# A change to a kernel

A Trainium2 kernel in Tile for eight cores. Each change is traced through the code before it is run; then its result is given, and at the end why.

## The inputs

From the reference program:

~~~python
kernel_name = 'mk_seq_preln_d1_jaxref_r8_267e6a'
~~~

The reference program's inputs, by name, type and shape, before any split over the cores:

~~~text
L0_attn_x: bfloat16 [32, 256, 128]
L0_attn_Wz: bfloat16 [128, 128]
L0_attn_bz: bfloat16 [128]
L0_attn_Wh: bfloat16 [128, 128]
L0_attn_bh: bfloat16 [128]
L0_ffn_ln_g: bfloat16 [128]
L0_ffn_ln_b: bfloat16 [128]
L0_ffn_abel_w: bfloat16 [128, 128]
L0_ffn_abel_b: bfloat16 [128]
L0_ffn_gate_w_moe: bfloat16 [128, 8]
L0_ffn_gate_b_moe: bfloat16 [8]
L0_ffn_w1: bfloat16 [8, 128, 512]
L0_ffn_b1: bfloat16 [8, 512]
L0_ffn_w2: bfloat16 [8, 512, 128]
L0_ffn_b2: bfloat16 [8, 128]
L0_ffn_gens: bfloat16 [3, 128, 128]
L0_ffn_mix_w: bfloat16 [256, 1]
L0_ffn_mix_b: bfloat16 [1]
~~~

## The kernel

This version passes the check below.

~~~python
import concourse.bass as bass
import concourse.tile as tile
from concourse import mybir
from concourse.replica_groups import get_cc_xor_peer_info
F32 = mybir.dt.float32
BF16 = mybir.dt.bfloat16
U32 = mybir.dt.uint32
AF = mybir.ActivationFunctionType
OP = mybir.AluOpType
EPS = 1e-5
NB = 4
DEG = 13
K0 = 3
C = 64
def input_shard_spec():
    return {"L0_attn_x": (("core_a", "core_b", "hbm"), None, None)}
class Plan:
    def __init__(self, slots, ready, free):
        self.ops, self.writer, self.slots = [], {}, slots
        self.ready, self.free = ready, free
    def op(self, eng, dur, fn, r=(), w=(), pr=0, alloc=None, rel=None, lat=0.0):
        deps = []
        for k in r:
            deps.append(self.writer[k] if k in self.writer else float(self.ready[k]))
        o = dict(eng=eng, dur=dur, fn=fn, deps=deps, pr=(pr, len(self.ops)), alloc=alloc, rel=rel, lat=lat)
        self.ops.append(o)
        for k in w:
            self.writer[k] = o
        return o
    def order(self):
        free = dict(self.free)
        slots = {k: [0.0] * n for k, n in self.slots.items()}
        todo, done = list(self.ops), []
        while todo:
            best = None
            cand = {}
            for o in todo:
                if "rt" not in o:
                    if any(isinstance(d, dict) and "end" not in d for d in o["deps"]):
                        continue
                    o["rt"] = max([0.0] + [d if isinstance(d, float) else
                                           d["end"] + d["lat"] + (0.06 if d["eng"] == o["eng"] else 0.11) for d in o["deps"]])
                if o["alloc"] and not slots[o["alloc"]]:
                    continue
                t = max(o["rt"], free[o["eng"]], min(slots[o["alloc"]]) if o["alloc"] else 0.0)
                cand.setdefault(o["eng"], []).append((t, o))
                if best is None or t < best:
                    best = t
            assert best is not None, "no operation can start"
            eng = next(e for e, c in cand.items() if min(t for t, _ in c) == best)
            o = min((o for t, o in cand[eng] if t <= best + 0.03), key=lambda o: o["pr"])
            t = max(best, o["rt"])
            o["start"], o["end"] = t, t + o["dur"]
            free[eng] = o["end"]
            if o["alloc"]:
                slots[o["alloc"]].remove(min(slots[o["alloc"]]))
            if o["rel"]:
                slots[o["rel"]].append(o["end"] + 0.1)
            todo.remove(o)
            done.append(o)
        return sorted(done, key=lambda o: o["start"])
def kernel(tc, ins, outs):
    nc = tc.nc
    ins = {k: v[:] for k, v in ins.items()}
    out = outs[0][:]
    x_in = ins["L0_attn_x"]
    with (
        tc.sbuf_pool(name="const", bufs=1) as cp,
        tc.sbuf_pool(name="work", bufs=2) as wp,
        tc.tile_pool(name="scratch", bufs=1, space=bass.MemoryType.DRAM) as dp,
        tc.psum_pool(name="psf", bufs=1) as psf,
        tc.psum_pool(name="psh", bufs=2) as psh,
        tc.psum_pool(name="psy", bufs=2) as psy,
        tc.manual_schedule(),
    ):
        nc.scalar.preload_act_table_set("gelu_and_others")
        xt = [cp.tile([128, 2, 128], BF16, name=f"x{b}") for b in range(NB)]
        xv = [x_in[b].rearrange("(p j) d -> p j d", j=2) for b in range(NB)]
        wzr = cp.tile([128, 128], BF16, name="wzr")
        whr = cp.tile([128, 128], BF16, name="whr")
        gens = cp.tile([128, 3, 128], BF16, name="gens")
        awg = cp.tile([128, 136], BF16, name="awg")
        bzr = cp.tile([1, 128], BF16, name="bzr")
        bias = cp.tile([128, 264], BF16, name="bias")
        rows = cp.tile([5, 128], BF16, name="rows")
        b1r = cp.tile([8, 512], BF16, name="b1r")
        hmb = cp.tile([128, 1], BF16, name="hmb")
        b2z = cp.tile([128, 2, 128], BF16, name="b2z")
        w1 = [cp.tile([128, 4, 512], BF16, name=f"w1_{q}") for q in range(2)]
        w2 = [cp.tile([128, 4, 4, 128], BF16, name=f"w2_{q}") for q in range(2)]
        ones_f = cp.tile([128, 128], F32, name="ones_f")
        ident = cp.tile([128, 128], BF16, name="ident")
        mhalf = cp.tile([128, 4], F32, name="mhalf")
        ones = cp.tile([128, 128], BF16, name="ones")
        half = cp.tile([128, 256], BF16, name="half")
        kw = [cp.tile([128, 128], BF16, name=f"kw{h}") for h in range(2)]
        umat = cp.tile([128, 128], BF16, name="umat")
        iota8 = cp.tile([128, 8], F32, name="iota8")
        iotac = cp.tile([128, C], BF16, name="iotac")
        sidx = cp.tile([128, 1], F32, name="sidx")
        bh = cp.tile([128, 264], BF16, name="bh")
        for b in range(NB):
            nc.sync.dma_start(out=xt[b][:], in_=xv[b])
        nc.scalar.dma_start(out=wzr[:], in_=ins["L0_attn_Wz"][:, :])
        nc.scalar.dma_start(out=whr[:], in_=ins["L0_attn_Wh"][:, :])
        nc.scalar.dma_start(out=gens[:], in_=ins["L0_ffn_gens"].rearrange("g i j -> i g j"))
        nc.vector.memset(ones_f[:], 1.0)
        nc.vector.memset(half[:], 0.5)
        nc.gpsimd.affine_select(out=ident[:], in_=ones_f[:], pattern=[[-1, 128]], base=0,
                                channel_multiplier=1, compare_op=OP.is_equal, fill=0.0)
        nc.vector.memset(mhalf[:], -0.5)
        nc.vector.memset(bias[:], 0.0)
        nc.gpsimd.dma_start(out=bzr[:], in_=ins["L0_attn_bz"].unsqueeze(0))
        nc.gpsimd.dma_start(out=bias[0:1, 0:128], in_=ins["L0_attn_bh"].unsqueeze(0))
        nc.sync.dma_start(out=rows[0:1, :], in_=ins["L0_ffn_ln_g"].unsqueeze(0))
        nc.sync.dma_start(out=rows[1:2, :], in_=ins["L0_ffn_ln_b"].unsqueeze(0))
        nc.sync.dma_start(out=rows[2:4, :], in_=ins["L0_ffn_mix_w"].rearrange("(a p) o -> a (p o)", a=2))
        nc.sync.dma_start(out=rows[4:5, :], in_=ins["L0_ffn_abel_b"].unsqueeze(0))
        nc.sync.dma_start(out=awg[:, 0:128], in_=ins["L0_ffn_abel_w"][:, :])
        nc.sync.dma_start(out=awg[:, 128:136], in_=ins["L0_ffn_gate_w_moe"][:, :])
        nc.sync.dma_start(out=bias[0:1, 128:256], in_=ins["L0_ffn_abel_b"].unsqueeze(0))
        nc.sync.dma_start(out=bias[0:1, 256:264], in_=ins["L0_ffn_gate_b_moe"].unsqueeze(0))
        nc.sync.dma_start(out=b1r[:], in_=ins["L0_ffn_b1"][:, :])
        for q in range(2):
            nc.sync.dma_start(out=w1[q][:], in_=ins["L0_ffn_w1"][4 * q:4 * q + 4].rearrange("e d f -> d e f"))
            nc.sync.dma_start(out=w2[q][:], in_=ins["L0_ffn_w2"][4 * q:4 * q + 4].rearrange("e (p c) d -> p e c d", c=4))
        warm = psh.tile([128, 512], F32, tag="h", name="warm")
        for i in range(12):
            nc.tensor.matmul(warm[:, 0:256], half[:, 0:128], half[:], start=True, stop=True)
        for h in range(2):
            nc.vector.memset(kw[h][:], 0.0)
        nc.vector.memset(b2z[:], 0.0)
        nc.vector.memset(ones[:], 1.0)
        for hj in range(2):
            for pr in range(2):
                r0 = 64 * hj + 32 * pr + 8
                nc.sync.dma_start(out=b2z[r0:r0 + 8, pr, :], in_=ins["L0_ffn_b2"][:, :])
        nc.sync.dma_start(out=hmb[:], in_=ins["L0_ffn_mix_b"].unsqueeze(0).to_broadcast([128, 1]))
        ready = dict(x0=2.1, x1=2.85, x2=3.55, x3=4.6, wz=2.65, wh=3.35, gens=4.5, bz=3.55, bh=4.6, rows=5.7, awg=6.4,
                     bias=7.5, b1r=8.2, w1_0=9.7, w2_0=11.3, w1_1=12.8, w2_1=14.4, b2z=15.0, hmb=15.1, ident=1.6, const=1.0)
        eng0 = dict(DVE=2.05, ACT=3.4, Pool=3.0, PE=3.2, SP=14.0)
        K = Plan(dict(t0=1, z0=1, t1=1, z1=1, h=2, y=2, hh=4), ready, eng0)
        D = {}
        V, S, G, T = nc.vector, nc.scalar, nc.gpsimd, nc.tensor
        def pe(cols, n=1):
            return (max(cols, 50) / 1.95 + 6 * n) / 1000.0
        wT = cp.tile([128, 2, 128], BF16, name="wT")
        cols = cp.tile([128, 8], F32, name="cols")
        b1c = cp.tile([128, 4, 8], F32, name="b1c")
        hmf = cp.tile([128, 1], F32, name="hmf")
        m2c = cp.tile([128, 1], BF16, name="m2c")
        NI = cp.tile([128, 129], BF16, name="NI")
        def f():
            D["wps"] = psf.tile([128, 2, 128], BF16, tag="z1", name="wps")
            T.transpose(D["wps"][:, 0, :], wzr[:], ident[:])
            T.transpose(D["wps"][:, 1, :], whr[:], ident[:])
        K.op("PE", pe(256, 2), f, r=["wz", "wh", "ident"], w=["wps"], pr=0, alloc="z1")
        K.op("ACT", 0.158, lambda: S.activation(wT[:, 0, :], D["wps"][:, 0, :], AF.Copy), r=["wps"], w=["wTa"], pr=0)
        K.op("ACT", 0.158, lambda: S.activation(wT[:, 1, :], D["wps"][:, 1, :], AF.Copy, scale=0.5), r=["wps", "wTa"], w=["wT"], pr=0, rel="z1")
        def f():
            D["bzp"] = psf.tile([128, 1], F32, tag="t1", name="bzp")
            T.matmul(D["bzp"][:], bzr[:], half[0:1, 0:1], start=True, stop=True)
        K.op("PE", 0.15, f, r=["bz"], w=["bzp"], pr=0.5, alloc="t1")
        K.op("DVE", 0.07, lambda: V.tensor_copy(out=cols[:, 5:6], in_=D["bzp"][:]), r=["bzp"], w=["hbz"], pr=0.5, rel="t1")
        def f():
            D["cps"] = psf.tile([128, 8], BF16, tag="z0", name="cps")
            T.transpose(D["cps"][:, 0:5], rows[:], ident[0:5, 0:5])
        K.op("PE", 0.15, f, r=["rows", "ident", "tpe0"] if False else ["rows", "ident"], w=["cps"], pr=2.5, alloc="z0")
        K.op("DVE", 0.07, lambda: V.tensor_copy(out=cols[:, 0:5], in_=D["cps"][:, 0:5]), r=["cps"], w=["cols"], pr=2.5, rel="z0")
        K.op("DVE", 0.07, lambda: V.tensor_copy(out=m2c[:], in_=cols[:, 3:4]), r=["cols"], w=["m2c"], pr=9)
        K.op("DVE", 0.07, lambda: V.tensor_copy(out=NI[:, 128:129], in_=cols[:, 2:3]), r=["cols"], w=["NIc"], pr=9)
        K.op("DVE", 0.07, lambda: V.tensor_scalar(out=hmf[:], in0=hmb[:], scalar1=0.5, scalar2=None, op0=OP.mult), r=["hmb"], w=["hmf"], pr=9)
        K.op("Pool", 0.26, lambda: G.tensor_scalar(out=NI[:, 0:128], in0=ident[:], scalar1=-1.0, scalar2=0.0, op0=OP.mult, op1=OP.add),
             r=["ident"], w=["NI"], pr=9)
        def f():
            G.affine_select(out=umat[:], in_=ones_f[:], pattern=[[1, 128]], base=0, channel_multiplier=-1, compare_op=OP.is_ge, fill=0.0)
            G.iota(iota8[:], [[1, 8]], base=0, channel_multiplier=0, allow_small_or_imprecise_dtypes=True)
            G.iota(iotac[:], [[1, C]], base=1, channel_multiplier=0, allow_small_or_imprecise_dtypes=True)
            G.iota(sidx[:], [[0, 1]], base=1, channel_multiplier=1, allow_small_or_imprecise_dtypes=True)
        K.op("Pool", 0.52, f, w=["iota"], pr=3)
        K.op("DVE", 0.07, lambda: V.tensor_scalar(out=sidx[C:128, :], in0=sidx[C:128, :], scalar1=-float(C), scalar2=None, op0=OP.add),
             r=["iota"], w=["sidx"], pr=9)
        def f():
            D["b1p"] = psf.tile([128, 4, 8], BF16, tag="z1", name="b1p")
            b1v = b1r[:].rearrange("e (p c) -> e c p", c=4)
            for c in range(4):
                T.transpose(D["b1p"][:, c, :], b1v[:, c, :], ident[0:8, 0:8])
        K.op("PE", 0.2, f, r=["b1r", "ident"], w=["b1p"], pr=6, alloc="z1")
        K.op("DVE", 0.1, lambda: V.tensor_copy(out=b1c[:], in_=D["b1p"][:]), r=["b1p"], w=["b1c"], pr=5, rel="z1")
        xnT = cp.tile([128, 1024], BF16, name="xnT")
        m8 = [cp.tile([128, 4, 8], F32, name=f"m8_{h}") for h in range(2)]
        ix = [cp.tile([128, 4, 8], U32, name=f"ix_{h}") for h in range(2)]
        xh, abT, base = {}, {}, {}
        def front(b, pr):
            n = lambda k: f"{k}.{b}"
            t_, z_ = f"t{b % 2}", f"z{b % 2}"
            x = xt[b]
            mk = lambda k, s, d: cp.tile(s, d, name=f"{k}{b}")
            st, mv, ve, rs = mk("st", [128, 2, 6], F32), mk("mv", [128, 2, 2], F32), mk("ve", [128, 2], F32), mk("rs", [128, 2], F32)
            xn, x1T = mk("xn", [128, 2, 128], BF16), mk("x1T", [128, 128, 2], BF16)
            th, aa, bb, hs = mk("th", [128, 256], F32), mk("aa", [128, 256], F32), mk("bb", [128, 256], F32), mk("hs", [128, 256], BF16)
            x1, st2, mv2 = mk("x1_", [128, 2, 128], F32), mk("st2_", [128, 2, 6], F32), mk("mv2_", [128, 2, 2], F32)
            v2, r2 = mk("v2_", [128, 4], F32), mk("r2_", [128, 4], F32)
            xh[b], abT[b], base[b] = mk("xh", [128, 2, 128], BF16), mk("abT", [128, 2, 128], BF16), mk("base", [128, 2, 128], F32)
            r1p, mr, bs, ab = mk("r1p", [128, 2], F32), mk("mr", [128, 2], F32), mk("bs", [128, 2, 128], F32), mk("ab", [128, 2, 128], F32)
            op = K.op
            for j in range(2):
                op("DVE", 0.202, lambda j=j: V.bn_stats(out=st[:, j, :], in_=x[:, j, :]), r=[f"x{b}"], w=[n(f"st{j}")], pr=pr)
            for j in range(2):
                op("DVE", 0.075, lambda j=j: V.bn_aggr(out=mv[:, j, :], in_=st[:, j, :]), r=[n(f"st{j}")], w=[n(f"mv{j}")], pr=pr)
            op("DVE", 0.07, lambda: V.tensor_scalar(out=ve[:], in0=mv[:, :, 1], scalar1=EPS, scalar2=None, op0=OP.add),
               r=[n("mv0"), n("mv1")], w=[n("ve")], pr=pr)
            op("Pool", 0.664, lambda: G.tensor_tensor(out=rs[:], in0=ve[:], in1=mhalf[:, 0:2], op=OP.pow), r=[n("ve")], w=[n("rs")], pr=pr)
            for j in range(2):
                op("DVE", 0.223, lambda j=j: V.tensor_scalar(out=xn[:, j, :], in0=x[:, j, :], scalar1=mv[:, j, 0:1], scalar2=rs[:, j:j + 1],
                                                             op0=OP.subtract, op1=OP.mult), r=[n("rs")], w=[n(f"xn{j}")], pr=pr)
            def f():
                D[n("tp")] = psf.tile([128, 2, 128], BF16, tag=t_, name="tp")
                for j in range(2):
                    T.transpose(D[n("tp")][:, j, :], xn[:, j, :], ident[:])
            op("PE", pe(256, 2), f, r=[n("xn0"), n("xn1"), "ident"], w=[n("tp")], pr=pr, alloc=t_)
            op("ACT", 0.264, lambda: S.activation(x1T[:].rearrange("d p j -> d j p"), D[n("tp")][:], AF.Copy), r=[n("tp")], w=[n("x1T")], pr=pr, rel=t_)
            rhs = x1T[:].rearrange("d p j -> d (p j)")
            def f():
                D[n("zh")] = psf.tile([128, 2, 256], F32, tag=z_, name="zh")
                T.matmul(D[n("zh")][:, 0, :], wT[:, 0, :], rhs, start=True, stop=True)
            op("PE", pe(256), f, r=[n("x1T"), "wT"], w=[n("zh0")], pr=pr, alloc=z_)
            def f():
                T.matmul(D[n("zh")][:, 1, :], wT[:, 1, :], rhs, start=True, stop=False)
                T.matmul(D[n("zh")][:, 1, :], bias[:, 0:128], half[:], start=False, stop=True)
            op("PE", pe(512, 2), f, r=[n("zh0"), "bh"], w=[n("zh1")], pr=pr)
            op("ACT", 0.358, lambda: S.activation(th[:], D[n("zh")][:, 0, :], AF.Tanh, bias=cols[:, 5:6], scale=0.5),
               r=[n("zh0"), "hbz", n("zh1")], w=[n("th")], pr=pr)
            op("Pool", 0.363, lambda: G.tensor_scalar(out=aa[:], in0=th[:], scalar1=-0.5, scalar2=0.5 + 1e-8, op0=OP.mult, op1=OP.add),
               r=[n("th")], w=[n("aa")], pr=pr)
            op("DVE", 0.335, lambda: V.scalar_tensor_tensor(out=bb[:], in0=th[:], scalar=1.0, in1=D[n("zh")][:, 1, :], op0=OP.add, op1=OP.mult),
               r=[n("th"), n("zh1")], w=[n("bb")], pr=pr, rel=z_)
            op("DVE", 0.582, lambda: V.tensor_tensor_scan(out=hs[:], data0=aa[:], data1=bb[:], initial=0.0, op0=OP.mult, op1=OP.add),
               r=[n("aa"), n("bb")], w=[n("hs")], pr=pr)
            hv = hs[:].rearrange("e (p j) -> e j p", j=2)
            def f():
                D[n("hp")] = psf.tile([128, 2, 128], F32, tag=t_, name="hp")
                for j in range(2):
                    T.matmul(D[n("hp")][:, j, :], ident[:], x[:, j, :], start=True, stop=False)
                    T.matmul(D[n("hp")][:, j, :], hv[:, j, :], ident[:], start=False, stop=True)
            op("PE", pe(512, 4), f, r=[n("hs")], w=[n("hp")], pr=pr, alloc=t_)
            for j in range(2):
                op("DVE", 0.202, lambda j=j: V.bn_stats(out=st2[:, j, :], in_=D[n("hp")][:, j, :]), r=[n("hp")], w=[n(f"st2{j}")], pr=pr)
            op("ACT", 0.264, lambda: S.activation(x1[:], D[n("hp")][:], AF.Copy), r=[n("hp"), n("st20"), n("st21")], w=[n("x1")], pr=pr, rel=t_)
            for j in range(2):
                op("DVE", 0.075, lambda j=j: V.bn_aggr(out=mv2[:, j, :], in_=st2[:, j, :]), r=[n(f"st2{j}")], w=[n(f"mv2{j}")], pr=pr)
            def f():
                V.tensor_scalar(out=v2[:, 0:2], in0=mv2[:, :, 1], scalar1=1.0 + EPS, scalar2=EPS * EPS, op0=OP.mult, op1=OP.add)
                V.tensor_scalar(out=v2[:, 2:4], in0=mv2[:, :, 1], scalar1=EPS, scalar2=None, op0=OP.add)
            op("DVE", 0.14, f, r=[n("mv20"), n("mv21")], w=[n("v2")], pr=pr)
            op("Pool", 0.983, lambda: G.tensor_tensor(out=r2[:], in0=v2[:], in1=mhalf[:], op=OP.pow), r=[n("v2")], w=[n("r2")], pr=pr)
            for j in range(2):
                op("DVE", 0.256, lambda j=j: V.tensor_scalar(out=xh[b][:, j, :], in0=x1[:, j, :], scalar1=mv2[:, j, 0:1], scalar2=r2[:, j:j + 1],
                                                             op0=OP.subtract, op1=OP.mult), r=[n("r2"), n("x1")], w=[n(f"xh{j}")], pr=pr)
            def f():
                D[n("tp2")] = psf.tile([128, 256], BF16, tag=t_, name="tp2")
                for j in range(2):
                    T.transpose(D[n("tp2")][:, j * 128:(j + 1) * 128], xh[b][:, j, :], ident[:])
            op("PE", pe(256, 2), f, r=[n("xh0"), n("xh1")], w=[n("tp2")], pr=pr, alloc=t_)
            nT = xnT[:, b * 256:(b + 1) * 256]
            op("DVE", 0.319, lambda: V.tensor_scalar(out=nT, in0=D[n("tp2")][:], scalar1=cols[:, 0:1], scalar2=cols[:, 1:2], op0=OP.mult, op1=OP.add),
               r=[n("tp2"), "cols"], w=[n("xnT")], pr=pr, rel=t_)
            def f():
                D[n("ag")] = psf.tile([128, 2, 136], F32, tag=t_, name="ag")
                for j in range(2):
                    T.matmul(D[n("ag")][:, j, :], xnT[:, b * 256 + j * 128: b * 256 + (j + 1) * 128], awg[:], start=True, stop=False)
                    T.matmul(D[n("ag")][:, j, :], ones[:], bias[:, 128:264], start=False, stop=True)
            op("PE", pe(544, 4), f, r=[n("xnT"), "awg", "bias"], w=[n("ag")], pr=pr, alloc=t_)
            def f():
                D[n("at")] = psf.tile([128, 256], F32, tag=z_, name="at")
                T.matmul(D[n("at")][:], awg[:, 0:128], nT, start=True, stop=True)
            op("PE", pe(256), f, r=[n("xnT"), "awg"], w=[n("at")], pr=pr + 0.2, alloc=z_)
            h, q = b // 2, 2 * (b % 2)
            def f():
                for j in range(2):
                    V.max(out=m8[h][:, q + j, :], in_=D[n("ag")][:, j, 128:136])
                for j in range(2):
                    V.max_index(out=ix[h][:, q + j, :], in_max=m8[h][:, q + j, :], in_values=D[n("ag")][:, j, 128:136])
            op("DVE", 0.36, f, r=[n("ag")], w=[n("ix")], pr=pr)
            op("ACT", 0.264, lambda: S.activation(ab[:], D[n("ag")][:, :, 0:128], AF.Gelu), r=[n("ag"), n("ix")], w=[n("ab")], pr=pr + 0.3, rel=t_)
            op("ACT", 0.358, lambda: S.activation(abT[b][:].rearrange("p j d -> p (j d)"), D[n("at")][:], AF.Gelu, bias=cols[:, 4:5]),
               r=[n("at")], w=[n("abT")], pr=pr + 0.3, rel=z_)
            def f():
                G.tensor_scalar(out=r1p[:], in0=r2[:, 2:4], scalar1=1.0, scalar2=1.0, op0=OP.mult, op1=OP.add)
                G.tensor_tensor(out=mr[:], in0=mv2[:, :, 0], in1=r2[:, 2:4], op=OP.mult)
                G.tensor_scalar(out=mr[:], in0=mr[:], scalar1=-1.0, scalar2=0.0, op0=OP.mult, op1=OP.add)
            op("Pool", 0.3, f, r=[n("r2")], w=[n("mr")], pr=pr + 5)
            for j in range(2):
                op("Pool", 0.421, lambda j=j: G.tensor_scalar(out=bs[:, j, :], in0=x1[:, j, :], scalar1=r1p[:, j:j + 1], scalar2=mr[:, j:j + 1],
                                                              op0=OP.mult, op1=OP.add), r=[n("mr"), n("x1")], w=[n(f"bs{j}")], pr=pr + 5)
            op("Pool", 0.679, lambda: G.tensor_tensor(out=base[b][:], in0=bs[:], in1=ab[:], op=OP.add), r=[n("ab"), n("bs0"), n("bs1")], w=[n("base")], pr=pr + 5)
        kd = [dp.tile([128, 128], BF16, name=f"kd{h}") for h in range(2)]
        kb = [cp.tile([128, 2, 1024], BF16, name=f"kb{h}") for h in range(2)]
        keyv = [kw[h][:].rearrange("p (j b q) -> p b j q", j=2, b=2) for h in range(2)]
        kT = [cp.tile([128, 128], BF16, name=f"kT{h}") for h in range(2)]
        def route(h, pr):
            n = lambda k: f"{k}.h{h}"
            mkt = lambda k, s, d: cp.tile(s, d, name=f"{k}h{h}")
            ixf, oh, mk = mkt("ixf", [128, 4, 2], F32), mkt("oh", [128, 4, 2, 8], F32), mkt("mk", [128, 4, 8], BF16)
            dl, tw, ww, ow = mkt("dl", [128, 4], F32), mkt("tw", [128, 4], F32), mkt("ww", [128, 4, 2], F32), mkt("ow", [128, 4, 2, 8], F32)
            op = K.op
            ixs = [f"ix.{2 * h}", f"ix.{2 * h + 1}"]
            op("DVE", 0.075, lambda: V.tensor_copy(out=ixf[:], in_=ix[h][:, :, 0:2]), r=ixs, w=[n("ixf")], pr=pr)
            op("DVE", 0.075, lambda: V.tensor_tensor(out=dl[:], in0=m8[h][:, :, 0], in1=m8[h][:, :, 1], op=OP.subtract), r=ixs, w=[n("dl")], pr=pr)
            op("ACT", 0.097, lambda: S.activation(tw[:], dl[:], AF.Tanh, scale=0.5), r=[n("dl")], w=[n("tw")], pr=pr)
            op("DVE", 0.135, lambda: V.tensor_tensor(out=oh[:], in0=iota8[:].unsqueeze(1).unsqueeze(1).to_broadcast([128, 4, 2, 8]),
                                                     in1=ixf[:].unsqueeze(3).to_broadcast([128, 4, 2, 8]), op=OP.is_equal), r=[n("ixf"), "iota"], w=[n("oh")], pr=pr)
            op("DVE", 0.102, lambda: V.tensor_tensor(out=mk[:], in0=oh[:, :, 0, :], in1=oh[:, :, 1, :], op=OP.add), r=[n("oh")], w=[n("mk")], pr=pr)
            def f():
                D[n("cum")] = psf.tile([128, 4, 8], F32, tag="t0", name="cum")
                T.matmul(D[n("cum")][:].rearrange("p a e -> p (a e)"), umat[:], mk[:].rearrange("p a e -> p (a e)"), start=True, stop=True)
            op("PE", 0.05, f, r=[n("mk"), "iota"], w=[n("cum")], pr=pr, alloc="t0")
            def f():
                V.tensor_scalar(out=ww[:, :, 0], in0=tw[:], scalar1=0.5, scalar2=0.5, op0=OP.mult, op1=OP.add)
                V.tensor_scalar(out=ww[:, :, 1], in0=tw[:], scalar1=-0.5, scalar2=0.5, op0=OP.mult, op1=OP.add)
            op("DVE", 0.142, f, r=[n("tw")], w=[n("ww")], pr=pr + 0.1)
            op("DVE", 0.102, lambda: V.tensor_tensor(out=keyv[h][:, :, :, 0:8], in0=D[n("cum")][:].rearrange("p (b j) e -> p b j e", b=2),
                                                     in1=mk[:].rearrange("p (b j) e -> p b j e", b=2), op=OP.mult), r=[n("cum")], w=[n("key")], pr=pr, rel="t0")
            op("DVE", 0.135, lambda: V.tensor_tensor(out=ow[:], in0=oh[:], in1=ww[:].unsqueeze(3).to_broadcast([128, 4, 2, 8]), op=OP.mult),
               r=[n("ww")], w=[n("ow")], pr=pr + 0.1)
            owv = ow[:].rearrange("p (b j) k e -> p b j k e", b=2)
            op("DVE", 0.102, lambda: V.tensor_tensor(out=keyv[h][:, :, :, 8:16], in0=owv[:, :, :, 0, :], in1=owv[:, :, :, 1, :], op=OP.add),
               r=[n("ow"), n("key")], w=[n("wk")], pr=pr + 0.1)
            def f():
                D[n("kp")] = psf.tile([128, 128], BF16, tag="t1", name="kp")
                T.transpose(D[n("kp")][:], kw[h][:], ident[:])
            op("PE", pe(128), f, r=[n("wk")], w=[n("kp")], pr=pr + 0.2, alloc="t1")
            op("ACT", 0.158, lambda: S.activation(kT[h][:], D[n("kp")][:], AF.Copy), r=[n("kp")], w=[n("kT")], pr=pr + 0.2, rel="t1")
            op("SP", 0.6, lambda: nc.sync.dma_start(out=kd[h][:, :], in_=kT[h][:]), r=[n("kT")], w=[n("kd")], pr=pr, lat=2.0)
            def f():
                for j in range(2):
                    src = kd[h][64 * j:64 * j + 64, :].rearrange("(b q) t -> b q t", b=2)[:, 0:8, :].rearrange("b q t -> b (q t)")
                    nc.sync.dma_start(out=kb[h][64 * j:64 * j + 64], in_=src.unsqueeze(0).to_broadcast([64, 2, 1024]))
            op("SP", 1.2, f, r=[n("kd")], w=[n("kb")], pr=pr, lat=3.0)
        mT = [cp.tile([128, 2, 2, 128], BF16, name=f"mT{h}") for h in range(2)]
        xga = cp.tile([128, 8, 2, 4, C], BF16, name="xga")
        wsl = cp.tile([128, 8, 4], F32, name="wsl")
        ysb = cp.tile([128, 8, 4, 128], BF16, name="ysb")
        def gather(h, pr, act, pool):
            n = lambda k: f"{k}.h{h}"
            D[n("P")] = cp.tile([128, 4, 8, C], BF16, name=f"P{h}")
            P = D[n("P")]
            xg = xga[:, :, h]
            for a in range(4):
                b, j = 2 * h + a // 2, a % 2
                gt = f"z{a % 2}" if h else "h"
                i0 = iotac[:].unsqueeze(1).to_broadcast([128, 8, C])
                i1 = keyv[h][:, a // 2, j, 0:8].unsqueeze(2).to_broadcast([128, 8, C])
                if a in pool:
                    K.op("Pool", 1.15, lambda a=a, i0=i0, i1=i1: G.tensor_tensor(out=P[:, a], in0=i0, in1=i1, op=OP.subtract), r=[n("key")], w=[n(f"Pd{a}")], pr=pr)
                    K.op("DVE", 0.2, lambda a=a: V.tensor_scalar(out=P[:, a].rearrange("p e s -> p (e s)"), in0=P[:, a].rearrange("p e s -> p (e s)"), scalar1=0.0,
                                                                 scalar2=None, op0=OP.is_equal), r=[n(f"Pd{a}")], w=[n(f"P{a}")], pr=pr)
                else:
                    K.op("DVE", 0.602, lambda a=a, i0=i0, i1=i1: V.tensor_tensor(out=P[:, a], in0=i0, in1=i1, op=OP.is_equal), r=[n("key")], w=[n(f"P{a}")], pr=pr)
                def f(a=a, b=b, j=j, gt=gt):
                    D[n(f"gp{a}")] = (psf if h else psh).tile([128, 8, C], F32, tag=gt, name="gp")
                    T.matmul(D[n(f"gp{a}")][:].rearrange("p e s -> p (e s)"), xh[b][:, j, :], P[:, a].rearrange("p e s -> p (e s)"), start=True, stop=True)
                K.op("PE", pe(512), f, r=[n(f"P{a}"), f"xh{j}.{b}"], w=[n(f"gp{a}")], pr=pr, alloc=gt)
                if a in act:
                    K.op("ACT", 0.664, lambda a=a: S.activation(xg[:, :, a, :], D[n(f"gp{a}")][:], AF.Identity, scale=cols[:, 0:1], bias=cols[:, 1:2]),
                         r=[n(f"gp{a}"), "cols"], w=[n(f"xg{a}")], pr=pr, rel=gt)
                else:
                    K.op("DVE", 0.719, lambda a=a: V.tensor_scalar(out=xg[:, :, a, :], in0=D[n(f"gp{a}")][:], scalar1=cols[:, 0:1], scalar2=cols[:, 1:2],
                                                                   op0=OP.mult, op1=OP.add), r=[n(f"gp{a}"), "cols"], w=[n(f"xg{a}")], pr=pr, rel=gt)
            def f():
                D[n("wsp")] = psy.tile([128, 8, 2], F32, tag="y", name="wsp")
                for a in range(4):
                    b, j = a // 2, a % 2
                    for e in range(8):
                        T.matmul(D[n("wsp")][64 * j:64 * j + 64, e, b:b + 1], P[:, a, e, :], keyv[h][:, b, j, 8 + e:9 + e], start=True, stop=True)
            K.op("PE", 1.0, f, r=[n(f"P{a}") for a in range(4)] + [n("wk")], w=[n("wsp")], pr=pr + 0.6, alloc="y")
            K.op("DVE", 0.081, lambda: V.tensor_copy(out=wsl[:, :, 2 * h:2 * h + 2], in_=D[n("wsp")][:]), r=[n("wsp")], w=[n("wsl")], pr=pr + 0.6, rel="y")
        def expert(e, hs, pr):
            n = lambda k: f"{k}.{e}.{hs[0]}"
            nh = len(hs)
            xgs = [f"xg{a}.h{h}" for a in range(4) for h in hs]
            w1v = w1[e // 4][:, e % 4, :].rearrange("d (p c) -> d c p", c=4)
            rhs = xga[:, e, hs[0]:hs[0] + nh].rearrange("p h a s -> p (h a s)")
            w = 256 * nh
            per = 2 // nh
            pairs = [2 * h + b for h in hs for b in range(2)]
            p0 = pairs[0]
            for c0 in range(0, 4, per):
                def f(c0=c0):
                    if c0 == 0:
                        D[n("hh")] = wp.tile([128, 4, 512], BF16, tag="hh", bufs=4, name="hh")
                    hp = D[n(f"hp{c0}")] = psh.tile([128, 512], F32, tag="h", name="hps")
                    for c in range(per):
                        T.matmul(hp[:, c * w:(c + 1) * w], w1v[:, c0 + c, :], rhs, start=True, stop=True)
                K.op("PE", pe(512, per), f, r=xgs + [f"w1_{e // 4}"], w=[n(f"hp{c0}")], pr=pr, alloc="h")
                for c in range(per):
                    K.op("ACT", 0.358 if nh == 1 else 0.571,
                         lambda c=c, c0=c0: S.activation(D[n("hh")][:, c0 + c, 0:w], D[n(f"hp{c0}")][:, c * w:(c + 1) * w], AF.Gelu, bias=b1c[:, c0 + c, e:e + 1]),
                         r=[n(f"hp{c0}"), "b1c"], w=[n(f"hh{c0 + c}")], pr=pr, rel="h" if c == per - 1 else None)
            for i, p in enumerate(pairs):
                def f(i=i, p=p):
                    if i == 0:
                        D[n("yp")] = psy.tile([128, 4, 128], F32, tag="y", name="yp")
                    for c in range(4):
                        T.matmul(D[n("yp")][:, i, :], D[n("hh")][:, c, i * 128:(i + 1) * 128], w2[e // 4][:, e % 4, c, :], start=(c == 0), stop=(c == 3))
                K.op("PE", pe(512, 4), f, r=[n(f"hh{c}") for c in range(4)] + [f"w2_{e // 4}"] + ([n(f"yp{i - 1}")] if i else []),
                     w=[n(f"yp{i}")], pr=pr + 0.015, alloc="y" if i == 0 else None)
            m = len(pairs)
            K.op("DVE", 0.07 + 0.133 * m, lambda: V.tensor_tensor(out=ysb[:, e, p0:p0 + m, :], in0=D[n("yp")][:, 0:m, :],
                                                                  in1=wsl[:, e, p0:p0 + m].unsqueeze(2).to_broadcast([128, m, 128]), op=OP.mult),
                 r=[n(f"yp{m - 1}")] + [f"wsl.h{h}" for h in hs], w=[f"ysb{e}.h{h}" for h in hs], pr=pr, rel="y")
        pt = [cp.tile([128, 2, 8, 128], BF16, name=f"pt{h}") for h in range(2)]
        def scatter(h, order, pr):
            n = lambda k: f"{k}.h{h}"
            tg = ("t0", "t1") if h == 0 else ("z0", "z1")
            K.op("DVE", 0.663, lambda: V.tensor_scalar(out=pt[h][:].rearrange("p b e t -> p (b e t)"), in0=kb[h][:].rearrange("p b f -> p (b f)"), scalar1=sidx[:], scalar2=None,
                                                       op0=OP.is_equal), r=[n("kb"), "sidx"], w=[n("pt")], pr=pr)
            def f():
                D[n("sp")] = [psf.tile([128, 4, 128], F32, tag=tg[0], name="sp0"), None]
            K.op("PE", 0.001, f, r=[f"ysb{order[0]}.h{h}", n("pt"), "b2z", "kT.h0", "kT.h1"] + [f"xg{a}.h1" for a in range(4)], w=[n("spa")], pr=pr, alloc=tg[0])
            def f():
                D[n("sp")][1] = psf.tile([128, 4, 128], F32, tag=tg[1], name="sp1")
                sp = D[n("sp")]
                for b in range(2):
                    for j in range(2):
                        r = slice(64 * j, 64 * j + 64)
                        T.matmul(sp[j][:, b, :], b2z[r, b, :], kT[h][r, :], start=(b == 0), stop=False)
            K.op("PE", 0.3, f, r=[n("spa")], w=[n("s-1")], pr=pr + 0.02, alloc=tg[1])
            for i, e in enumerate(order):
                def f(e=e, i=i):
                    sp = D[n("sp")]
                    for b in range(2):
                        for j in range(2):
                            r = slice(64 * j, 64 * j + 64)
                            T.matmul(sp[j][:, b, :], ysb[r, e, 2 * h + b, :], pt[h][r, b, e, :], start=False, stop=(i == 7 and b == 1))
                K.op("PE", 0.25, f, r=[f"ysb{e}.h{h}", n(f"s{i - 1}")], w=[n(f"s{i}")], pr=pr + 0.03)
            K.op("ACT", 0.264, lambda: S.activation(mT[h][:, 0], D[n("sp")][0][:, 0:2, :], AF.Copy), r=[n("s7")], w=[n("mT0")], pr=pr - 0.1, rel=tg[0])
            K.op("DVE", 0.331, lambda: V.tensor_copy(out=mT[h][:, 1], in_=D[n("sp")][1][:, 0:2, :]), r=[n("s7")], w=[n("mT1")], pr=pr - 0.1, rel=tg[1])
        A0 = cp.tile([128, 128], BF16, name="A0")
        AT = cp.tile([128, 2, 128], BF16, name="AT")
        Hs = [cp.tile([128, 3, 128], BF16, name=f"H{i}") for i in range(2)]
        PT = cp.tile([128, 128], BF16, name="PT")
        R = cp.tile([128, 129], BF16, name="R")
        RT = cp.tile([128, 128], BF16, name="RT")
        def rotation(pr):
            op = K.op
            def f():
                D["gT"] = psy.tile([128, 3, 128], BF16, tag="y", name="gT")
                for g in range(3):
                    T.transpose(D["gT"][:, g, :], gens[:, g, :], ident[:])
            op("PE", pe(384, 3), f, r=["gens", "ident"], w=["gT"], pr=pr, alloc="y")
            op("ACT", 0.158, lambda: S.activation(A0[:], D["gT"][:, 0, :], AF.Copy), r=["gT"], w=["A0"], pr=pr)
            op("ACT", 0.158, lambda: S.activation(Hs[0][:, 0, :], D["gT"][:, 0, :], AF.Copy, scale=1.0 / DEG), r=["gT"], w=["Ha"], pr=pr)
            op("ACT", 0.264, lambda: S.activation(AT[:], D["gT"][:, 1:3, :], AF.Copy), r=["gT"], w=["AT"], pr=pr, rel="y")
            op("ACT", 0.264, lambda: S.activation(Hs[0][:, 1:3, :], gens[:, 1:3, :], AF.Copy, scale=1.0 / DEG), r=["Ha", "AT", "A0"], w=["H"], pr=pr)
            cur = 0
            for k in range(DEG - 1, 0, -1):
                for g in range(3):
                    def f(g=g, cur=cur, k=k):
                        if g == 0:
                            D["eps"] = psy.tile([128, 3, 128], F32, tag="y", name="eps")
                        T.matmul(D["eps"][:, g, :], gens[:, 0, :] if g == 0 else AT[:, g - 1, :], Hs[cur][:, g, :], start=True, stop=False)
                        T.matmul(D["eps"][:, g, :], ident[:], A0[:] if g == 0 else gens[:, g, :], start=False, stop=k > 1)
                        if k == 1:
                            T.matmul(D["eps"][:, g, :], ident[:], ident[:], start=False, stop=True)
                    op("PE", pe(256, 2), f, r=["H"], w=[f"eps{g}"], pr=pr, alloc="y" if g == 0 else None)
                cur = 1 - cur
                op("ACT", 0.371, lambda cur=cur, k=k: S.activation(Hs[cur][:], D["eps"][:], AF.Copy, scale=1.0 / k),
                   r=["eps0", "eps1", "eps2"], w=["H"], pr=pr, rel="y")
            X = Hs[cur]
            def f():
                D["pt_"] = psy.tile([128, 128], F32, tag="y", name="pt_")
                T.matmul(D["pt_"][:], X[:, 1, :], X[:, 0, :], start=True, stop=True)
            op("PE", pe(128), f, r=["H"], w=["pt_"], pr=pr, alloc="y")
            op("ACT", 0.158, lambda: S.activation(PT[:], D["pt_"][:], AF.Copy), r=["pt_"], w=["PT"], pr=pr, rel="y")
            def f():
                D["rp"] = psy.tile([128, 2, 128], F32, tag="y", name="rp")
                T.matmul(D["rp"][:, 0, :], PT[:], X[:, 2, :], start=True, stop=True)
                T.matmul(D["rp"][:, 1, :], X[:, 2, :], PT[:], start=True, stop=True)
            op("PE", pe(256, 2), f, r=["PT"], w=["rp"], pr=pr, alloc="y")
            op("ACT", 0.158, lambda: S.activation(R[:, 0:128], D["rp"][:, 0, :], AF.Copy), r=["rp"], w=["Ra"], pr=pr)
            op("ACT", 0.158, lambda: S.activation(RT[:], D["rp"][:, 1, :], AF.Copy), r=["rp"], w=["RT"], pr=pr, rel="y")
            def f():
                D["rm"] = psy.tile([128, 1], F32, tag="y", name="rm")
                T.matmul(D["rm"][:], RT[:], m2c[:], start=True, stop=True)
            op("PE", 0.05, f, r=["RT", "m2c"], w=["rm"], pr=pr, alloc="y")
            op("ACT", 0.06, lambda: S.activation(R[:, 128:129], D["rm"][:], AF.Copy), r=["rm", "Ra"], w=["R"], pr=pr, rel="y")
        every = [cp.tile([128, 8, 2, 128], BF16, name=f"every{b}") for b in range(NB)]
        mine = [cp.tile([128, 2, 128], BF16, name=f"mine{b}") for b in range(NB)]
        def tail(b, pr):
            n = lambda k: f"{k}.{b}"
            h, z_ = b // 2, f"z{b % 2}"
            t, g = cp.tile([128, 2], F32, name=f"t{b}"), cp.tile([128, 2], F32, name=f"g{b}")
            def f():
                nz = D[n("nz")] = psy.tile([128, 2, 129], F32, tag="y", name="nz")
                for j in range(2):
                    T.matmul(nz[:, j, :], mT[h][:, j, b % 2, :], R[:], start=True, stop=False)
                    T.matmul(nz[:, j, :], abT[b][:, j, :], NI[:], start=False, stop=True)
            K.op("PE", pe(516, 4), f, r=[f"mT0.h{h}", f"mT1.h{h}", "R", "NI", "NIc", n("abT")], w=[n("nz")], pr=pr, alloc="y")
            K.op("ACT", 0.146, lambda: S.activation(t[:], D[n("nz")][:, :, 128], AF.Tanh, bias=hmf[:], scale=0.5), r=[n("nz"), "hmf"], w=[n("t")], pr=pr)
            K.op("DVE", 0.07, lambda: V.tensor_scalar(out=g[:], in0=t[:], scalar1=0.5, scalar2=0.5, op0=OP.mult, op1=OP.add), r=[n("t")], w=[n("g")], pr=pr)
            for j in range(2):
                K.op("DVE", 0.263, lambda j=j: V.scalar_tensor_tensor(out=mine[b][:, j, :], in0=D[n("nz")][:, j, 0:128], scalar=g[:, j:j + 1],
                                                                      in1=base[b][:, j, :], op0=OP.mult, op1=OP.add),
                     r=[n("g"), n("base")], w=[n(f"mine{j}")], pr=pr, rel="y" if j else None)
        out_v = out.rearrange("(r b) (p j) d -> b p r (j d)", r=8, j=2)
        def send(cc, bs):
            for arm in tc.SwitchCoreId([mybir.EngineType.Pool, mybir.EngineType.SP], n=128):
                r = arm.logical % 8
                if r:
                    peer = get_cc_xor_peer_info(arm.logical, r, node_id_4=arm.node_id_4)
                    for b in bs:
                        cc.remote_dma(every[b][:, r], mine[b][:], remote_sem=cc.sems[b], pid=peer.peer_pid,
                                      routing_id=peer.peer_routing_id, dma_engine_mask=peer.peer_dma_mask)
                else:
                    total = sum(bin(get_cc_xor_peer_info(arm.logical + q, q, node_id_4=arm.node_id_4).peer_dma_mask).count("1")
                                for q in range(1, 8))
                    if bs[0] == 0:
                        cc.wait_entry_barrier(synchronizes=[every[0][:]])
                    for b in bs:
                        nc.sync.dma_start(out=out_v[b][:, 0], in_=mine[b][:].rearrange("p j d -> p (j d)"))
                    for b in bs:
                        cc.wait_inc(cc.sems[b], total, acquire=[every[b][:]])
                        nc.sync.dma_start(out=out_v[b][:, 1:8], in_=every[b][:, 1:8].rearrange("p r j d -> p r (j d)"))
        front(0, 0)
        front(1, 1)
        route(0, 1.1)
        rotation(2.9)
        front(2, 3)
        front(3, 3.2)
        gather(0, 2, (0, 1, 3), (3,))
        route(1, 3.5)
        gather(1, 4, (), (0, 1, 2, 3))
        seq = [(e, [0]) for e in range(K0)] + [(e, [0, 1]) for e in range(K0, 8)] + [(e, [1]) for e in range(K0)]
        for i, (e, hs) in enumerate(seq):
            expert(e, hs, 6 + 0.01 * i)
        scatter(0, list(range(8)), 6.5)
        tail(0, 5.5)
        tail(1, 5.6)
        scatter(1, list(range(K0, 8)) + list(range(K0)), 6.6)
        tail(2, 7)
        tail(3, 7.1)
        K.op("Pool", 0.1, lambda: send(D["cc"], [0, 1]), r=[f"mine{j}.{b}" for j in range(2) for b in range(2)], pr=9)
        K.op("Pool", 0.1, lambda: send(D["cc"], [2, 3]), r=[f"mine{j}.{b}" for j in range(2) for b in range(2, 4)], pr=9)
        ops = K.order()
        at = min(i for i, o in enumerate(ops) if o["pr"][0] == 5.5)
        for o in ops[:at]:
            o["fn"]()
        with tc.collective(replica_groups=[list(range(8))], shared_outs=[e[:] for e in every], sems=NB) as cc:
            D["cc"] = cc
            for o in ops[at:]:
                o["fn"]()
        print("PLAN", max(o["end"] for o in ops), {e: round(sum(o["dur"] for o in ops if o["eng"] == e), 1) for e in eng0})
~~~

## The check

Each version is built for the chip and then run in the instruction-level simulator with its race detector on. The run must end, and the outputs must be finite and agree with the reference within bounds. A version can fail by a data race, a semaphore race, a deadlock, NaN or inf, wrong values, a read of memory that it has not written, or a refusal by the build. The simulator fills memory that was never written with NaN and refuses most reads of bytes that still belong to an earlier tile. Tile gives a tile its slot at its first write; tiles of one tag take their slots in the order in which the code first writes them, while other ready work may be reordered; a deadlock over slots is found when the kernel is built. The race detector takes semaphore waits and drains, with what follows from them, as order. Queue order serves between TensorE's matmuls and transposes, except in the row-tile case below; on another engine it does not order a compute instruction's write after an earlier compute instruction's read, whatever the distance. It also counts as data races, when nothing orders them, two engines on one PSUM bank and 32-partition quadrant, reads included; two matmuls from different row tiles of one tiling mode into one bank and quadrant; and two Pool instructions in which different Q7 cores both read or both write the same 16 partitions, the cores being counted from each operand's start partition. A wait on an engine's compute instruction covers its earlier compute instructions. Most reads of SBUF or PSUM bytes last written under another tensor's name are refused, padding included.

## Change 1, to the kernel above

~~~diff
--- before.py
+++ after.py
@@ -10,7 +10,6 @@
 EPS = 1e-5
 NB = 4
 DEG = 13
-K0 = 3
 C = 64
 def input_shard_spec():
     return {"L0_attn_x": (("core_a", "core_b", "hbm"), None, None)}
@@ -417,7 +416,7 @@
                                                        op0=OP.is_equal), r=[n("kb"), "sidx"], w=[n("pt")], pr=pr)
             def f():
                 D[n("sp")] = [psf.tile([128, 4, 128], F32, tag=tg[0], name="sp0"), None]
-            K.op("PE", 0.001, f, r=[f"ysb{order[0]}.h{h}", n("pt"), "b2z", "kT.h0", "kT.h1"] + [f"xg{a}.h1" for a in range(4)], w=[n("spa")], pr=pr, alloc=tg[0])
+            K.op("PE", 0.001, f, r=[f"ysb{e}.h{h}" for e in order[0]] + [n("pt"), "b2z", "kT.h0", "kT.h1"] + [f"xg{a}.h1" for a in range(4)], w=[n("spa")], pr=pr, alloc=tg[0])
             def f():
                 D[n("sp")][1] = psf.tile([128, 4, 128], F32, tag=tg[1], name="sp1")
                 sp = D[n("sp")]
@@ -426,16 +425,17 @@
                         r = slice(64 * j, 64 * j + 64)
                         T.matmul(sp[j][:, b, :], b2z[r, b, :], kT[h][r, :], start=(b == 0), stop=False)
             K.op("PE", 0.3, f, r=[n("spa")], w=[n("s-1")], pr=pr + 0.02, alloc=tg[1])
-            for i, e in enumerate(order):
-                def f(e=e, i=i):
+            for i, es in enumerate(order):
+                def f(es=es):
                     sp = D[n("sp")]
-                    for b in range(2):
-                        for j in range(2):
-                            r = slice(64 * j, 64 * j + 64)
-                            T.matmul(sp[j][:, b, :], ysb[r, e, 2 * h + b, :], pt[h][r, b, e, :], start=False, stop=(i == 7 and b == 1))
-                K.op("PE", 0.25, f, r=[f"ysb{e}.h{h}", n(f"s{i - 1}")], w=[n(f"s{i}")], pr=pr + 0.03)
-            K.op("ACT", 0.264, lambda: S.activation(mT[h][:, 0], D[n("sp")][0][:, 0:2, :], AF.Copy), r=[n("s7")], w=[n("mT0")], pr=pr - 0.1, rel=tg[0])
-            K.op("DVE", 0.331, lambda: V.tensor_copy(out=mT[h][:, 1], in_=D[n("sp")][1][:, 0:2, :]), r=[n("s7")], w=[n("mT1")], pr=pr - 0.1, rel=tg[1])
+                    for e in es:
+                        for b in range(2):
+                            for j in range(2):
+                                r = slice(64 * j, 64 * j + 64)
+                                T.matmul(sp[j][:, b, :], ysb[r, e, 2 * h + b, :], pt[h][r, b, e, :], start=False, stop=(e == 7 and b == 1))
+                K.op("PE", 0.1 + 0.14 * len(es), f, r=[f"ysb{e}.h{h}" for e in es] + [n(f"s{i - 1}")], w=[n(f"s{i}")], pr=pr - 0.1)
+            K.op("ACT", 0.264, lambda: S.activation(mT[h][:, 0], D[n("sp")][0][:, 0:2, :], AF.Copy), r=[n("s1")], w=[n("mT0")], pr=pr - 0.1, rel=tg[0])
+            K.op("DVE", 0.331, lambda: V.tensor_copy(out=mT[h][:, 1], in_=D[n("sp")][1][:, 0:2, :]), r=[n("s1")], w=[n("mT1")], pr=pr - 0.1, rel=tg[1])
         A0 = cp.tile([128, 128], BF16, name="A0")
         AT = cp.tile([128, 2, 128], BF16, name="AT")
         Hs = [cp.tile([128, 3, 128], BF16, name=f"H{i}") for i in range(2)]
@@ -525,23 +525,26 @@
         front(0, 0)
         front(1, 1)
         route(0, 1.1)
-        rotation(2.9)
+        rotation(5)
         front(2, 3)
         front(3, 3.2)
         gather(0, 2, (0, 1, 3), (3,))
         route(1, 3.5)
         gather(1, 4, (), (0, 1, 2, 3))
-        seq = [(e, [0]) for e in range(K0)] + [(e, [0, 1]) for e in range(K0, 8)] + [(e, [1]) for e in range(K0)]
-        for i, (e, hs) in enumerate(seq):
-            expert(e, hs, 6 + 0.01 * i)
-        scatter(0, list(range(8)), 6.5)
+        for e in range(8):
+            expert(e, [0], 6 + 0.01 * e)
+            expert(e, [1], 8 + 0.01 * e)
+        scatter(0, (range(0, 7), range(7, 8)), 6.5)
         tail(0, 5.5)
         tail(1, 5.6)
-        scatter(1, list(range(K0, 8)) + list(range(K0)), 6.6)
+        scatter(1, (range(0, 7), range(7, 8)), 8.5)
         tail(2, 7)
         tail(3, 7.1)
         K.op("Pool", 0.1, lambda: send(D["cc"], [0, 1]), r=[f"mine{j}.{b}" for j in range(2) for b in range(2)], pr=9)
         K.op("Pool", 0.1, lambda: send(D["cc"], [2, 3]), r=[f"mine{j}.{b}" for j in range(2) for b in range(2, 4)], pr=9)
+        for i in range(30):
+            K.ready[f"fill{i}"] = 4.5 + 0.9 * i
+            K.op("PE", pe(256), lambda: T.matmul(warm[:, 0:256], half[:, 0:128], half[:], start=True, stop=True), r=[f"fill{i}"], pr=50)
         ops = K.order()
         at = min(i for i, o in enumerate(ops) if o["pr"][0] == 5.5)
         for o in ops[:at]:
~~~

### Trace

1. The diff, hunk by hunk.
   - `K0` is removed.
   - `spa` in `scatter` now reads `ysb{e}.h{h}` for every e in `order[0]`.
   - The eight per-expert scatter steps become two steps, `s0` and `s1`. `stop` is keyed on `e == 7`, the priority is `pr - 0.1`, and the `mT` copies read `s1`. PSUM tags t0/t1 or z0/z1 are touched.
   - `rotation` moves from priority 2.9 to 5 (tag y).
   - Experts run one half at a time, 16 calls (tags h, y and hh).
   - `scatter(1)` moves to priority 8.5.
   - Thirty `fill` matmuls on PE write `warm[:, 0:256]`, which is a tile of `psh` tag "h" with `bufs=2`.

2. Does any use of `K0` or of the old step names remain? The only uses were in `seq` and in the second `scatter` call, and both are replaced. `enumerate(order)` over `(range(0, 7), range(7, 8))` gives i = 0 and 1. So `s0` reads `s-1`, `s1` reads `s0`, and both copies read `s1`. The names resolve.

3. Is the scatter sum complete? For h = 0, i = 0, e runs 0 to 6, with four matmuls per expert. Then i = 1 gives e = 7. All use `start=False`, and `stop` is set only at e = 7, b = 1. The bias matmuls in `s-1` use `start=(b == 0)`, once per bank sp0 and sp1. Block b = 1 of that bank then finds its bits clear and overwrites, after which everything adds. By the Trainium skill's PSUM page, one `first_mm` per bank is the sound idiom. Values are unchanged.

4. Do the half experts have legal shapes? With `hs=[0]`: nh = 1, w = 256, per = 2, and c0 = 0 and 2. Each `hps` takes two 256-column matmuls, 512 fp32 = 2 KiB = one bank. `hs=[1]` gives the same with `p0 = 2`. `ysb[:, e, p0:p0+2]` is written for h0 by the first call and for h1 by the second, so all 8 × 4 blocks are written before scatter reads them.

5. Can the planner itself stop with "no operation can start"? Tag y: `yp.e.1` holds a slot until its DVE multiply, which needs `wsl.h1`. `wsp.h1` has priority 4.6 and needs the `P` blocks and `wk`. The experts need `xg*.h1`, which come after those same `P` blocks. `wsp` is therefore ready earlier and ranks ahead of 8.x. Tags t and z are taken by scatter only after every `xg*.h1`; what still holds them drains through ACT or DVE. No cycle is seen in the plan.

6. `at` takes the first op with priority 5.5. Only `tail(0, 5.5)` gives that: fronts give 5, 6, 8 and 8.2 for their late work, and the scatter steps are 6.4 and 8.4. The collective still opens before any `mine` is written.

7. The fills are the next place. `K.ready[f"fill{i}"] = 4.5 + 0.9 * i` gives 4.5 for i = 0, 18.0 for i = 15 and 30.6 for i = 29. Each op is planned on PE with no `alloc` and priority 50. Operands are `half` (bf16, SBUF) and a 256-column fp32 output, legal. `half` is memset once and never rewritten, so no data hazard arises there.

8. What does `warm` own? It is made with `psh.tile([128, 512], F32, tag="h", name="warm")`. Its first write is in the twelve warm-up matmuls, so it takes one of the two "h" slots. Before the change its last access was the twelfth warm-up matmul, so the slot was free before the first `gp`. A tile is released only after all its accessors, and the accessors now include fill29, planned no earlier than 30.6 µs. From the first `gp` until then, tag "h" has one slot, not two.

9. Does the plan know this? `K = Plan(dict(t0=1, z0=1, t1=1, z1=1, h=2, y=2, hh=4), ready, eng0)` still says h = 2, and the fills carry no `alloc="h"`. `order()` therefore places a second "h" tile's first write while the first is still unread. The code is emitted in that order under `tc.manual_schedule()`.

10. Gather by hand: `gp0` is written and takes the last free slot. The planner lets `gp1` start on PE as soon as `P1` is ready, with `gp0`'s 0.664 µs ACT read possibly unfinished. The real `gp1` must await `gp0`'s release. If `gp0`'s reader depends on nothing later on PE, this merely delays PE.

11. Does a closing dependency arise? ACT is the slower side of the experts: 4 × 0.358 = 1.43 µs per half against about 1.1 µs on PE. So the plan's normal state is tile A being read and tile B already written. ACT work with a lower number is then inserted: rotation's copies (5 against 6 or 8), `abT` of the fronts, `mT0` (6.4 against 8), the tail's tanh (5.5). Take PE order: write A, write B, `eps0..2`; and ACT order: gelu c = 0 of A, the rotation copy of `eps`, gelu c = 1 of A. B then waits for A's release, that gelu waits behind the copy, the copy waits for `eps`, and `eps` sits behind B on PE. That is a cycle.

12. Could scheduling freedom dissolve it? If other ready PE work may pass B, `eps` runs and the cycle opens. The code asks for a manual order, and the printed lines do not show such freedom. If slots are granted strictly in emitted order, it is worse: B comes before A's last read and before fill29, so no slot can be freed.

13. Would the fills instead conflict in a bank? `warm` keeps its own slot, and only PE writes it. PSUM has 4 + 2 + 2 = 8 banks, unchanged. No race comes from this.

14. Weighing: the arithmetic, names and shapes hold. The fault is that `warm` keeps one of two "h" slots through fill29 while the emitted order assumes both. The forecast is a slot deadlock found when the kernel is built. The remaining doubt is whether the builder may reorder PE work around the blocked write.

Verdict before the run: it deadlocks (chance of passing: 22 in 100).

### Result

The version deadlocked.

~~~text
concourse.bass_interp.DeadlockException: Deadlock detected!
Tile hps_818 (needed by I-819, InstMatmult from kernel.py::393) is waiting for a slot of tag 'h' of pool 'psh' (bufs=2); all of that tag's slots are held by hps_813, warm_171.
If the tiles on a line above must be live at the same time, raise bufs= for their tag or give some of them another tag.
Core 0, ins I-820, InstMatmult from kernel.py::393 deadlocked waiting for instruction I-819, InstMatmult from kernel.py::393 to start in instruction I-820
Core 0, ins I-827, InstMatmult from kernel.py::404 deadlocked waiting for instruction I-820, InstMatmult from kernel.py::393 to start in instruction I-827
Core 0, ins I-828, InstMatmult from kernel.py::404 deadlocked waiting for instruction I-827, InstMatmult from kernel.py::404 to start in instruction I-828
Core 0, ins I-829, InstMatmult from kernel.py::404 deadlocked waiting for instruction I-828, InstMatmult from kernel.py::404 to start in instruction I-829
Core 0, ins I-834, InstMatmult from kernel.py::315 deadlocked waiting for instruction I-830, InstMatmult from kernel.py::404 to start in instruction I-834
Core 0, ins I-837, InstMatmult from kernel.py::404 deadlocked waiting for instruction I-834, InstMatmult from kernel.py::315 to start in instruction I-837
Core 0, ins I-838, InstMatmult from kernel.py::404 deadlocked waiting for instruction I-830, InstMatmult from kernels/tile_own_1
~~~

## Trying a fix

Steps 8 and 9 found it: `hps_818` needs tag `h` (bufs=2), while `warm_171`, held through the fills, and `hps_813` occupy both slots. All eight PSUM banks are taken, so each fill must briefly take a planned `h` slot instead of writing `warm`.

~~~diff
--- before.py
+++ after.py
@@ -545,5 +545,8 @@
         for i in range(30):
             K.ready[f"fill{i}"] = 4.5 + 0.9 * i
-            K.op("PE", pe(256), lambda: T.matmul(warm[:, 0:256], half[:, 0:128], half[:], start=True, stop=True), r=[f"fill{i}"], pr=50)
+            def f():
+                fill = psh.tile([128, 512], F32, tag="h", name="fill")
+                T.matmul(fill[:, 0:256], half[:, 0:128], half[:], start=True, stop=True)
+            K.op("PE", pe(256), f, r=[f"fill{i}"], pr=50, alloc="h", rel="h")
         ops = K.order()
         at = min(i for i, o in enumerate(ops) if o["pr"][0] == 5.5)
~~~

`warm` now ends with its twelve early matmuls. Each fill is one write whose slot the planner takes and returns, so every later `h` tile is emitted after the last access of the tile it replaces. The banks stay at eight. The remaining risk is tag `hh`: `Plan` lists four slots but no operation allocates them, so the new expert order could overrun them behind delayed `yp` steps. That seems less likely than a pass. Chance of passing: 80 in 100.

The patched version passed the check.

The run confirms the cause; the patched version was not run on a chip. For the check the patch cures the fault. The `hh` risk did not show, though the plan still allocates none. "must briefly take a planned `h` slot" is too strong: a planned `y` slot would also fit the eight banks. All thirty fills stay, but each may now wait for an `h` reader or delay an expert tile.

## Why change 1 failed

The rule: a tile waits until a slot of its tag is free, and a slot is free only after the last access of the tile that holds it. A hand-written plan that counts the slots of a tag and relies on all of them must therefore count every tile of that tag that is live. In the original kernel the plan could leave `warm` out, because its last access came before any planned operation.

On a chip. The build stops while the instructions are being ordered, so no program exists and nothing reaches a chip.

The trace in hindsight. The forecast was right. Steps 8 and 9 decided it. The times 18.0 and 30.6, 1.43 µs against about 1.1, and the 8 banks recount correctly.

Step 3's "Values are unchanged" holds only up to rounding, since half 1 formerly added experts 3 to 7 before 0 to 2.

Step 12's "so no slot can be freed" does not hold for every tile of tag "h": `expert(e, [0], ...)` reads every `xg{a}.h0`, so four `gp` tiles had already gone through the one remaining slot before the stop.

The message settles the doubt of step 14: PE work did not pass the blocked write. Step 11's ACT order was an example; its `eps` copy is not named in the printed part of the message, which does not show what held back the last read of `hps_813`. The patched version leaves the order of experts and the rotation's priority as the change set them, and passes.

To carry over. When filler work is added that touches an existing tile of a shared tag, check how long that tile now stays live, and whether a hand-written slot plan for the tag counts the slot it holds.
